# A change to a kernel

A Trainium2 kernel in raw Bass. Each change is traced through the code before it is run; then its result is given, and at the end why.

## The inputs

From the reference program:

~~~python
kernel_name = 'mk_adaln_d1_jaxref_r4_e501ff'
_drawn_inputs = setup_inputs
def setup_inputs(seed: int=0):
    np.random.seed(seed)
    _w = jnp.asarray
    def _L0_attn_setup():
        import jax, jax.numpy as jnp
        import numpy as np
        N_HEAD = 16
        key = jax.random.key(seed)
        k1, k2, k3 = jax.random.split(key, 3)
        B, T, C = (4, 512, 512)
        x = jax.random.normal(k1, (B, T, C), dtype=jnp.float32)
        W_attn = jax.random.normal(k2, (3 * C, C), dtype=jnp.float32) * 0.02
        W_proj = jax.random.normal(k3, (C, C), dtype=jnp.float32) * 0.02
        return {'x': x, 'W_attn': W_attn, 'W_proj': W_proj}
    _L0_attn_in = _L0_attn_setup()
    def _L0_ffn_setup():
        import jax, jax.numpy as jnp
        import numpy as np
        B, P = (32, 64)
        DIMS = [512, 1024, 1024, 512]
        key = jax.random.key(seed)
        ks = jax.random.split(key, 7)
        def lin(k, fan_out, fan_in):
            s = 1.0 / np.sqrt(fan_in)
            return jax.random.uniform(k, (fan_out, fan_in), jnp.float32, -s, s)
        return {'classifier_input': jax.random.normal(ks[0], (B, P, DIMS[0]), jnp.float32), 'W1': lin(ks[1], DIMS[1], DIMS[0]), 'b1': jax.random.uniform(ks[2], (DIMS[1],), jnp.float32, -0.02, 0.02), 'W2': lin(ks[3], DIMS[2], DIMS[1]), 'b2': jax.random.uniform(ks[4], (DIMS[2],), jnp.float32, -0.02, 0.02), 'W3': lin(ks[5], DIMS[3], DIMS[2]), 'b3': jax.random.uniform(ks[6], (DIMS[3],), jnp.float32, -0.02, 0.02)}
    _L0_ffn_in = _L0_ffn_setup()
    _L0_c = _w((lambda *s: np.random.randn(*s).astype(np.float32) * 0.05)(8, 512))
    _L0_wmod = _w((lambda *s: np.random.randn(*s).astype(np.float32) * 0.05)(512, 6 * 512) * 512 ** (-0.5))
    _d = {'L0_attn_x': _L0_attn_in['x'], 'L0_attn_W_attn': _L0_attn_in['W_attn'], 'L0_attn_W_proj': _L0_attn_in['W_proj'], 'L0_ffn_W1': _L0_ffn_in['W1'], 'L0_ffn_b1': _L0_ffn_in['b1'], 'L0_ffn_W2': _L0_ffn_in['W2'], 'L0_ffn_b2': _L0_ffn_in['b2'], 'L0_ffn_W3': _L0_ffn_in['W3'], 'L0_ffn_b3': _L0_ffn_in['b3'], 'L0_c': _L0_c, 'L0_wmod': _L0_wmod}
    _x0 = _d['L0_attn_x']
    _d['L0_attn_x'] = jax.random.normal(jax.random.fold_in(jax.random.key(seed), 1), (8, 512, 512), dtype=_x0.dtype)
    del _x0
    return _d
def setup_inputs(seed=0):
    import zlib
    import numpy as np
    out = dict(_drawn_inputs(seed))
    spreads = {}
    factors = {'L0_attn_W_attn': 8.0,
     'L0_attn_W_proj': 8.0,
     'L0_ffn_W1': 10.56,
     'L0_ffn_b1': 64.0,
     'L0_ffn_b2': 64.0,
     'L0_ffn_b3': 63.723,
     'L0_ffn_W2': 2.973}
    for name, (base, spread) in spreads.items():
        noise = np.random.default_rng([zlib.crc32(name.encode()), seed]).standard_normal(out[name].shape)
        drawn = base * np.exp(spread * noise) if base else spread * noise
        out[name] = jnp.asarray(drawn.astype(out[name].dtype))
    for name, factor in factors.items():
        out[name] = (out[name] * factor).astype(out[name].dtype)
    return out
~~~

## The kernel

This version passes the check below. Parts that the changes do not touch are left out, as marked.

~~~python
from contextlib import ExitStack
import concourse.bass as bass
from concourse import mybir
F32 = mybir.dt.float32
F32R = mybir.dt.float32r
F16 = mybir.dt.float16
BF16 = mybir.dt.bfloat16
ALU = mybir.AluOpType
ACT = mybir.ActivationFunctionType
AX = mybir.AxisListType
P = 128
B, T, C = 8, 512, 512
H, D = 16, 32
F = 1024
NC_ = C // P
NF = F // P
NT = T // P
PAIRS = H // 2
GROUPS = H // 4
UNITS = 5
# ... lines 21 to 41 left out
def build(nc, x, wqkv_t, wproj_t, w1_t, b1_c, w2_t, b2_c, w3_t, b3, c_t, wmod, attn_dram, gate_dram, y_dram,
          y2_dram, x2_dram, out):
    with ExitStack() as ctx:
# ... lines 45 to 47 left out
        layer_program(nc, mem, x, wqkv_t, c_t, wmod, ident, mod_cols, attn_dram, gate_dram, y_dram, y2_dram, x2_dram,
                      wproj_t, w1_t, w2_t, w3_t, b1_c, b2_c, b3, out)
# ... lines 50 to 59 left out
def diagonals(bank, u, by_key):
    first = {t: col if by_key else col + P * t for u2, _, t, col in (BY_KEY if by_key else BY_QUERY) if u2 == u}
    if u in (0, 2):
        at = list(first.values())[0]
        return bank[:, at:at + P]
    if u == 4:
        at = 0 if by_key else P
        return bank[:].rearrange("p (h n) -> p h n", h=2)[:, :, at:at + P]
    at = min(first.values())
    return bank[:, at:at + 2 * P].rearrange("p (h n) -> p h n", h=2)
# ... lines 70 to 76 left out
NEXT_FROM = 4
# ... lines 78 to 85 left out
SLOT_ORDER = [(NEXT_FROM + i) % PAIRS for i in range(PAIRS)]
WORK = {p: [[] for _ in range(UNITS)] for p in SLOT_ORDER}
for i, p in enumerate(SLOT_ORDER):
    for j in range(PER_SLOT[i]):
        WORK[p][j * UNITS // PER_SLOT[i] if i else TURN_AT[j]].append(SEQUENCE[sum(PER_SLOT[:i]) + j])
CARRIED = [[item for item, at in zip(SEQUENCE[sum(PER_SLOT):], CARRIED_AT) if at == u] for u in range(UNITS)]
# ... lines 92 to 99 left out
def layer_program(nc, mem, x, wqkv_t, c_t, wmod, ident, mod_cols, attn_dram, gate_dram, y_dram, y2_dram, x2_dram,
                  wproj_t, w1_t, w2_t, w3_t, b1_c, b2_c, b3, out):
# ... lines 102 to 114 left out
    b1_cols = mem.sb("b1_cols", [P, NF])
    b2_cols = mem.sb("b2_cols", [P, NF])
    shift = mem.sb("mlp_shift", [P, NT])
    with ExitStack() as attention_ctx:
# ... lines 119 to 139 left out
        prob = amem.sb("prob", [P, UNITS, 512])
        with ExitStack() as wm_ctx:
            wm = Memory(nc, wm_ctx).sb("wmod_sb", [P, 2, NC_, C])
        prob_hi = amem.sb("prob_hi", [P, 2, UNITS, 512], F16)
        prob_lo = amem.sb("prob_lo", [P, 2, UNITS, 512], F16)
# ... lines 145 to 176 left out
    def lin_no(n, unit):
        return LIN * n + ORDER.index(unit)
    def w_block(tile, k):
        return tile[:, :, W_ORDER[k]:W_ORDER[k] + W_BLOCK]
    def w_part(part, k):
        first = W_ORDER[k]
        if first < 2 * C:
            return wqk[:, part, :, first:first + W_BLOCK]
        return wv[:, part, :, first - 2 * C:first - 2 * C + W_BLOCK]
    def w_ready(f):
        at = (f % 2) * C + f // 2 * P
        return 1 + max(k for k, first in enumerate(W_ORDER) if first <= at < first + W_BLOCK)
# ... lines 189 to 193 left out
    def lin_bank_of(unit):
        return lin_bank[ORDER.index(unit) % 2]
    def turn_bank_of(n, c):
        return score_bank[c - 2] if n == 0 and c >= 2 else lin_bank_of((TURN, c))
    def full_of(n, c):
        return o[:, c - 2].rearrange("p t n -> p (t n)") if n == 0 and c >= 2 else full[:, c % 2, :]
    def v_no(n, g, t):
        return V_UNITS * n + NT * g + t
    def v_before(g, t):
        place = ORDER.index((V, g, t))
        return max([NT * o[1] + o[2] + 1 for i, o in enumerate(ORDER[:place]) if o[0] == V and (place - i) % 2 == 0],
                   default=0)
    def unit_no(b, p, u):
        return PAIRS * UNITS * b + UNITS * p + u
    def behind(b, p, lag, first):
        if p < lag:
            return None if first else (b - 1, p - lag + PAIRS)
# ... lines 211 to 216 stand in the diff
        if p >= PAIRS:
            return []
        late = [(b, item) for item in CARRIED[u]] if p == NEXT_FROM else []
        if p >= NEXT_FROM and not more:
            return late
        return late + [(b + 1 if p >= NEXT_FROM else b, item) for item in WORK[p][u]]
    def before_first():
        return [item for p in range(NEXT_FROM, PAIRS) for step in WORK[p] for item in step]
    TAIL = 4
    def over_batches(engine, slot):
        for p in range(PAIRS):
            slot(0, p, True, True)
        for b in range(1, B - 1):
            for p in range(PAIRS):
                slot(b, p, False, True)
        for p in range(PAIRS + TAIL):
            slot(B - 1, p, False, False)
    class Released:
        def query_key_weights(self, engine):
            engine.wait_ge(lin_done, lin_no(B - 1, (QK, 2 * GROUPS - 1)) + 1)
        def unit_reached(self, engine, p, u):
            if p < PAIRS:
                engine.wait_ge(score_done, unit_no(B - 1, p, u) + 1)
            elif p < PAIRS + 2:
                engine.wait_ge(key_done, unit_no(B - 1, p - 2, u) + 1)
        def projections(self, engine):
            engine.wait_ge(lin_done, LIN * B)
# ... lines 244 to 248 left out
        def value_rest(self, engine):
            engine.wait_ge(v_split, V_CREDITS + V_UNITS * B)
        def key_scores(self, engine, pair):
            engine.wait_ge(key_done, unit_no(B - 1, pair, UNITS))
# ... lines 253 to 271 left out
    mlp_sync, mlp_pool, mlp_act, mlp_dve, mlp_pe = mlp(
        nc, mem, x, attn_dram, gate_dram, y_dram, y2_dram, x2_dram, wproj_t, w1_t, w2_t, w3_t, b1_c, b2_c, b3, ident,
        mod_cols, out, stats, mean_var, var_eps, rstd, minus_half, b1_cols, b2_cols, shift, Released())
    with nc.Block() as block:
        @block.sync
        def _(sp):
# ... lines 278 to 306 left out
                sp.dma_start(w_block(raw, k), wqkv_t.rearrange("(c p) n -> p c n", p=P)[:, :, first:first + W_BLOCK])\
                    .then_inc(raw_in[k], 16)
            for half in range(2):
                sp.wait_ge(mod_mm, half + 1)
                load_mod(sp, 2 + half)
            load_mod(sp, 4)
            for item in before_first():
                after_item(0, item)
            def slot(b, p, first, more):
                if p == 0 and more:
                    wait_apart(sp, lin_done, lin_no(b, (TURN, NC_ - 1)) + 1, (o_out[0], 16))
                    load_x(b + 1)
                for u in range(UNITS):
                    if first and (p, u) == (3, 0):
                        sp.wait_ge(gate_step, GATE_STEPS)
                        sp.dma_start(gate_dram.rearrange("b (g n) -> b g n", g=2), gates[:]).then_inc(gates_out, 16)
# ... lines 323 to 329 stand in the diff
                        sp.dma_start(attn_dram[done[0], :, cols].rearrange("(t p) n -> p t n", p=P),
                                     o[:, g % 2]).then_inc(o_out[g % 2], 16)
                    if u == 2 and not first and rows_on_sync(b, p):
                        n, q = behind(b, p, 1, first)
                        sp.wait_ge(turn_taken, 1 + PAIRS * n + q + 1)
                        for part in range(2):
                            sp.dma_start(max_rows_of(q, part), f32(max_rows[:, part, :])).then_inc(max_in[q], 16)
                    if not more:
                        early(p, u)
            early, mlp_rest = mlp_sync(sp)
            over_batches(sp, slot)
            mlp_rest()
        @block.gpsimd
        def _(pool):
            nc.gpsimd.memset(minus_half[:], -0.5).then_inc(consts, 1)
# ... lines 345 to 369 left out
            def low_part(n, item):
# ... lines 371 to 379 left out
                rest = full[:, ORDER.index((V, g, t)) % 2, 0:C // 2].rearrange("p (h d) -> p h d", d=D)
# ... lines 381 to 392 left out
            def slot(b, p, first, more):
# ... lines 394 to 405 left out
                for u in range(UNITS):
# ... lines 407 to 411 left out
                    done = behind(b, p, 4, first)
                    if u == 0 and done:
                        n, q = done
# ... lines 415 to 432 left out
        def _(act):
# ... lines 434 to 439 left out
            def modulate(n, c):
# ... lines 441 to 444 left out
                elif n:
# ... lines 446 to 451 left out
            def v_high_parts(n, g, t):
# ... lines 453 to 457 left out
                nc.scalar.copy(v[:, t, hs, 2 * D:3 * D], heads(full[:, ORDER.index((V, g, t)) % 2, 0:C // 2]))\
                    .then_inc(v_mid_ready, 1)
            def after_item(n, item, very_first=False):
# ... lines 461 to 472 left out
                elif item[0] == QK:
# ... lines 474 to 500 left out
            def slot(b, p, first, more):
                if first and p == 2:
                    act.wait_ge(mod_turned, 2)
                for u in range(UNITS):
# ... lines 505 to 512 left out
                    if key:
                        n, q = key
                        bank = key_bank[(UNITS * q + u) % 2]
# ... lines 516 to 520 left out
                        if u in LO_ON_DVE:
                            act.wait_ge(lo_dve, len(LO_ON_DVE) * (PAIRS * n + q) + LO_ON_DVE.index(u) + 1)
                        else:
                            act.wait_ge(lo_pool, len(LO_ON_POOL) * (PAIRS * n + q) + LO_ON_POOL.index(u) + 1)
# ... lines 525 to 527 left out
                    if u == 2 and turned and not rows_on_sync(b, p):
                        n, q = turned
                        act.wait_ge(turn_taken, 1 + PAIRS * n + q + 1)
                        for part in range(2):
                            act.dma_start(max_rows_of(q, part), f32(max_rows[:, part, :])).then_inc(max_in[q], 16)
# ... lines 533 to 540 left out
        def _(dve):
# ... lines 542 to 571 left out
            def v_rest(n, g, t):
# ... lines 573 to 576 left out
                rest = heads(full[:, ORDER.index((V, g, t)) % 2, 0:C // 2])
# ... lines 578 to 595 left out
            def take_columns(s):
                dve.wait_ge(mod_turned, s + 1)
                at = s * 2 * NC_ * B
                made = o_bank[:, at:at + 2 * NC_ * B].rearrange("p (j b) -> p j b", b=B)
# ... lines 600 to 602 left out
            def gate_part(g, i):
# ... lines 604 to 608 left out
                elif i == 1:
                    dve.wait_ge(gate_step, made + 1)
                    nc.vector.tensor_tensor(gates[:, g], gates[:, g], sign[:, g], ALU.mult).then_inc(gate_step, 1)
                elif i == 2:
# ... lines 613 to 647 left out
            def slot(b, p, first, more):
                for u in range(UNITS):
# ... lines 650 to 669 left out
                    if p < PAIRS:
                        bank = score_bank[(UNITS * p + u) % 2]
# ... lines 672 to 687 left out
                    if more and (p, u) in STATS_AT:
                        row_stats(b + 1, (STATS_AT.index((p, u)),))
# ... lines 690 to 692 left out
                    if more and (p, u) in NORM_AT:
                        normalise(b + 1, (NORM_AT.index((p, u)),))
# ... lines 695 to 700 left out
        def _(pe):
# ... lines 702 to 708 left out
            def qk_terms(n, f, c):
# ... lines 710 to 713 left out
                at = (f % 2) * C + (f // 2) * P
                for k, (wl, hl) in enumerate(TERMS):
                    mm = nc.tensor.matmul(lin_bank_of((QK, f))[:], wqk[:, wl, c, at:at + P], h[:, hl, c, :],
                                          start=(c == 0 and k == 0), stop=(c == NC_ - 1 and k == 2))
                return mm
            def v_terms(n, g, t, i):
                at = g * C // 2
                if isinstance(n, int) and n == 0 and i == 0:
                    pe.wait_ge(w_lo, 1 + W_ORDER.index(2 * C + at))
                for c in (2 * i, 2 * i + 1):
                    for k, (wl, hl) in enumerate(TERMS):
                        mm = nc.tensor.matmul(lin_bank_of((V, g, t))[:, 0:C // 2], h[:, hl, c, t * P:(t + 1) * P],
                                              wv[:, wl, c, at:at + C // 2],
                                              start=(c == 0 and k == 0), stop=(c == NC_ - 1 and k == 2))
                return mm
            def do_item(n, item):
                if n == 0 and item in (qk(0)[0], qk(1)[0]):
                    pe.wait_ge(lin_taken, LIN_CREDITS + item[1] + 1)
                elif (item[0] == TURN or item[-1] == 0) and not (n == 0 and item[0] == TURN):
# ... lines 733 to 735 left out
                elif item[0] == QK:
# ... lines 737 to 755 left out
            def mod_columns(s):
                for j in (SHIFT, SCALE):
                    pe.wait_ge(mod_row, 2 * s + j + 1)
                    for block in range(NC_):
                        at = ((s * 2 + j) * NC_ + block) * B
                        mm = nc.tensor.transpose(o_bank[:, at:at + B], mod_rows[:, s, j, block * P:(block + 1) * P],
# ... lines 762 to 782 left out
            def masks(b, p, u, key):
                if p < PAIRS:
                    bank = score_bank[(UNITS * p + u) % 2]
# ... lines 786 to 788 left out
                if key:
                    bank = key_bank[(UNITS * key[1] + u) % 2]
# ... lines 791 to 793 left out
            def scores_by_query(b, p, u):
                bank = score_bank[(UNITS * p + u) % 2]
# ... lines 796 to 799 left out
                for _, hh, t, col in (r for r in BY_QUERY if r[0] == u):
                    head, n = 2 * p + hh, P * (t + 1)
                    rows = stack[head // 4][0:3 * D, :, head % 4, :]
                    mm = nc.tensor.matmul(bank[:, col:col + n], rows[:, 0, t * P:(t + 1) * P], rows[:, 1, 0:n],
# ... lines 804 to 806 left out
            def scores_by_key(b, p, u):
                bank = key_bank[(UNITS * p + u) % 2]
                if u == 0:
                    pe.wait_ge(max_in[p], (64 if p == PAIRS - 1 else 32) + 32 * b)
                for _, hh, t, col in (r for r in BY_KEY if r[0] == u):
                    head, n = 2 * p + hh, T - P * t
                    rows = stack[head // 4][0:3 * D + 2, :, head % 4, :]
                    mm = nc.tensor.matmul(bank[:, col:col + n], rows[:, 1, t * P:(t + 1) * P], rows[:, 0, t * P:T],
# ... lines 815 to 817 left out
            def weighted_values(b, p, hh):
# ... lines 819 to 826 left out
                for i in range(NT):
                    for j in range(i + 1):
                        u, col = place[j]
                        at = col + P * (i - j)
                        for part, low in ((prob_hi, 0), (prob_lo, D)):
                            mm = nc.tensor.matmul(o_bank[:, i * VW + low:(i + 1) * VW], part[:, p % 2, u, at:at + P],
                                                  v[:, j, head, low:VW], start=(j == 0 and part is prob_hi),
                                                  stop=(j == i and part is prob_lo))
                mm.then_inc(pv_done, 1)
            def slot(b, p, first, more):
# ... lines 837 to 843 left out
                for u in range(UNITS):
# ... lines 845 to 859 left out
                    if u == 1 and turned:
                        n, q = turned
                        pe.wait_ge(score_taken, SCORE_CREDITS + unit_no(n, q, UNITS))
# ... lines 863 to 876 left out
HB = T // 2
# ... lines 878 to 884 left out
BLOCKS = ((0, 0), (0, 1), (1, 0), (1, 1))
# ... lines 886 to 903 left out
    if n == B - 1 and what in (Y21, Y12):
        what = Y21 + Y12 - what
    if layer(n) < CONTRACT:
        return 10 * n + 2 * what + bank
    return 10 * CONTRACT * B + 5 * (n - CONTRACT * B) + what
def p1_no(n, bank):
    return 2 * n + bank if layer(n) < CONTRACT else 2 * CONTRACT * B + n - CONTRACT * B
RELU_ORDER = (C11, C22, C21, C12)
def relu_no(n, block, m):
    return 16 * n + 4 * RELU_ORDER.index(block) + m
TURNED, PROJ, ROWS = "turned", "proj", "rows"
AUX_AT = {(0, 3): [(PROJ, 1, 2)], (1, 3): [(PROJ, 1, 3)],
          (2, 1): [(TURNED, 2, 0)], (2, 3): [(TURNED, 2, 1)], (3, 1): [(TURNED, 2, 2)], (3, 3): [(TURNED, 2, 3)],
          (5, 1): [(ROWS, 1, 0)], (5, 3): [(ROWS, 1, 1)], (6, 1): [(ROWS, 1, 2)],
          (6, 3): [(ROWS, 1, 3), (PROJ, 2, 0), (PROJ, 2, 1)]}
# ... lines 919 to 925 stand in the diff
    + [(MIDDLE, s, half) for s in (4, 0, 1, 2, 3, 6, 5) for half in range(2)] + [(CONTRACT, s) for s in range(STEPS)]
W_NO = {item: i for i, item in enumerate(W_NEED)}
SUMS_W1, SUMS_W2, SUMS_W3 = 4, 12, 16
def twins(mem, name, shape):
    with ExitStack() as whole_ctx:
        whole = Memory(mem.nc, whole_ctx).sb(f"{name}_whole", shape)
    return whole, mem.sb(name, shape, F32R)
def mlp(nc, mem, x, attn_dram, gate_dram, y_dram, y2_dram, x2_dram, wproj_t, w1_t, w2_t, w3_t, b1_c, b2_c, b3, ident,
        mod_cols, out, stats, mean_var, var_eps, rstd, minus_half, b1_cols, b2_cols, shift, released):
    middle_ctx, contract_ctx = ExitStack(), ExitStack()
    with middle_ctx:
        mmem = Memory(nc, middle_ctx)
        w2_pairs = {s: twins(mmem, f"w2_{s}", [P, 2, 4, 512]) for s in (1, 5, 2, 0, 4, 3, 6)}
        w2_whole, w2 = ({s: pair[i] for s, pair in w2_pairs.items()} for i in range(2))
        s3, s2, s4 = (mmem.sb(f"y_sum{i}", [P, 2, 512]) for i in (3, 2, 4))
# ... lines 941 to 957 left out
    at = mem.sb("attn_tiles", [P, NT, C])
# ... lines 959 to 985 left out
    aux_bank = mem.banks("aux", 2)
    acc["e"] = mem.banks("sum_e", 2)
    const_in, gb_in = mem.sem("const_in"), mem.sem("gb_in")
# ... lines 989 to 1019 left out
    def block(n, i):
        if layer(n) > EXPAND:
            return blk[i][:]
        rows, cols = BLOCKS[i]
        return h2[:, 2 * rows:2 * rows + 2, HB * cols:HB * cols + HB]
# ... lines 1025 to 1039 left out
    def part(tile, n, half):
# ... lines 1041 to 1045 left out
    def proj_aux(k, t):
        return AUX_NO[(PROJ, k, t)] + 1
# ... lines 1048 to 1054 left out
    def sync_side(sp):
        def load_at(k):
            if k:
                sp.wait_ge(aux_done, AUX_NO[(TURNED, k - 1, 3)] + 1)
            released.batch_output(sp, k)
            sp.dma_start(at[:], rows_of(attn_dram, k)).then_inc(at_in, 16)
# ... lines 1061 to 1080 left out
        def load_block(n, i):
# ... lines 1082 to 1088 left out
            elif i >= 2:
# ... lines 1090 to 1099 left out
        def store_sum(n, s):
            sp.wait_ge(y_sum, 4 * (n - B) + SUM_OPS.index(s) + 1)
            src = {2: s3, 4: u2, 1: s2, 6: s4}[s]
            sp.dma_start(y_view(y2_dram, n - B, s), src[:]).then_inc(y2_out[s], 16)
        def load_late(n, s):
# ... lines 1105 to 1107 left out
            elif s in (0, 5):
                sp.wait_ge(op_sum, sum_no(n - 1, 3) + 1)
                sp.wait_ge(op_ready, op_no(n - 1, {0: 0, 5: 6}[s]) + 1)
            elif s == 6:
# ... lines 1112 to 1117 left out
        def store_x2(k):
            sp.wait_ge(x2_ready, NT * (k + 1))
            sp.dma_start(rows_of(x2_dram, k), xt[:, k % 2]).then_inc(x2_out[k % 2], 16)
        def load_at_tile(k, t):
            if k and t == 0:
                sp.wait_ge(aux_done, AUX_NO[(TURNED, k - 1, 3)] + 1)
            if t == 0:
                released.batch_output(sp, k)
            sp.dma_start(at[:, t], attn_dram[k, t * P:(t + 1) * P, :]).then_inc(at_in, 16)
        def load_x_tile(k, t):
            sp.dma_start(xt[:, k % 2, t], x[k, t * P:(t + 1) * P, :]).then_inc(x_in[k % 2], 16)
        def load_proj(c):
            sp.dma_start(wproj_whole[:, 1, c], wproj_t[c * P:(c + 1) * P, :]).then_inc(proj_in[c // 2], 16)
        def load_w1(i, c):
            dst = (w1_whole[0][:, 1], w1_whole[2][:, 0], w1_whole[5][:, 1], w1_whole[3][:, 1])[i]
            k_half, m_half = ((0, 0), (0, 1), (1, 1), (1, 0))[i]
# ... lines 1134 to 1176 stand in the diff
            if k == B - 1:
                load_block(B, 0)
                load_block(B, 1)
            if k + 2 < B:
                load_x(k + 2)
                load_ga(k + 2)
            if n:
                store_block(n - 1, C12)
            if k == B - 2:
                sp.wait_ge(aux_done, proj_aux(B - 1, 3))
                sp.dma_start(w2_whole[0][:, 1], w_block(w2_t, 0, 0, 4, 512)).then_inc(w2_in[0], 16)
                sp.dma_start(w2_whole[1][:, 0], w_block(w2_t, 1, 0, 4, 512)).then_inc(w2_in[3], 16)
            if k + 3 < B:
                load_at(k + 3)
            if k + 3 == B:
                sp.wait_ge(aux_done, AUX_NO[(TURNED, B - 1, 3)] + 1)
# ... lines 1193 to 1204 left out
        def middle(n):
            last = n == CONTRACT * B - 1
            extra = X2_AT.get(n, ())
# ... lines 1208 to 1252 left out
            for k in X2_AT.get(n + 1, ())[:1]:
# ... lines 1254 to 1293 left out
        def rest():
# ... lines 1295 to 1302 left out
            released.outputs(sp)
# ... lines 1304 to 1321 left out
    def act_side(act):
        def turned_hi(k, c):
            no = AUX_NO[(TURNED, k, c)]
            act.wait_ge(aux_done, no + 1)
            nc.scalar.copy(turned[:, 0, c, :], aux_bank[no % 2][:]).then_inc(att_hi, 1)
        def normalise(k):
            act.wait_ge(minus_mean, k + 1)
            act.wait_ge(x2_ready, NT * (k + 1))
            if k:
                act.wait_ge(aux_done, AUX_NO[(ROWS, k - 1, 3)] + 1)
# ... lines 1332 to 1334 left out
        def modulate(k, c):
            no = AUX_NO[(ROWS, k, c)]
# ... lines 1337 to 1340 left out
            else:
                released.key_scores(act, PAIRS - 1)
# ... lines 1343 to 1345 left out
        def hi(n, s):
# ... lines 1347 to 1350 left out
            elif s in RAW_OPS:
# ... lines 1352 to 1355 left out
            elif s in TEMP_OPS:
# ... lines 1357 to 1363 left out
        def first_product(n):
            for half in halves(n):
                act.wait_ge(prod_done, done_no(n, 0, half) + 1)
                if n >= CONTRACT * B + 2:
                    act.wait_ge(add_done, 4 * (n - 2 - CONTRACT * B) + RELU_ORDER.index(C22) + 1)
                elif half == 0 and n > B:
                    act.wait_ge(y2_out[5], 16 * min(n - B, B))
                    act.wait_ge(y_sum, 4 * min(n - B, B) - 2)
                elif half == 0 and n:
                    act.wait_ge(y_out[C22], 16 * n)
                nc.scalar.copy(part(p1, n, half), bank_of(n, 0, half)[:]).then_inc(p1_done, 1)
        def relu(n, i):
            bias = (b1_cols, b2_cols)[layer(n)]
            for m in range(4):
                here = made[i][:, m // 2, m % 2 * HB:m % 2 * HB + HB]
                src = here
                if i == C11:
# ... lines 1381 to 1385 left out
                    elif m == 0 and n:
                        act.wait_ge(y_out[C11], 16 * n)
                    src = acc["a"][m // 2][:, m % 2 * HB:m % 2 * HB + HB]
                elif m % 2 == 0:
# ... lines 1390 to 1392 left out
        def proj_hi(half):
            act.wait_ge(proj_in[half], 32)
            c = 2 * half
            nc.scalar.copy(wproj[:, 0, c:c + 2], wproj_whole[:, 1, c:c + 2]).then_inc(w_hi, 1)
# ... lines 1397 to 1404 left out
        def w2_hi(s):
            for half in range(2):
# ... lines 1407 to 1412 left out
                elif s == 0:
                    act.wait_ge(w_sum, SUMS_W1 + 4)
                elif s == 1:
                    act.wait_ge(w_sum, SUMS_W2)
                elif s == 2:
                    act.wait_ge(w_ready, W_NO[(MIDDLE, 4, 1)] + 1)
                elif s == 3:
                    act.wait_ge(w2_in[4], 16)
                elif s == 6:
                    act.wait_ge(prod_done, done_no(B - 1, 5, 1) + 1)
                    src = w2_whole[5][:, 0, c]
                elif s == 5:
                    act.wait_ge(w_ready, W_NO[(MIDDLE, 6, 1)] + 1)
                nc.scalar.copy(w2[s][:, 0, c], src).then_inc(w_hi, 1)
        def w3_hi(s):
# ... lines 1428 to 1442 stand in the diff
        def rest():
            normalise(0)
            for c in range(NC_):
                modulate(0, c)
            released.low_probabilities(act)
            hi(0, 0)
            released.probabilities(act)
            for s in (1, 2):
                w1_hi(s)
            hi(0, 1)
            act.wait_ge(const_in, 32)
            for k in range(B):
                expand(k)
            for k in range(B):
                middle(B + k)
            for k in range(B):
                contract(2 * B + k)
        def expand(n):
# ... lines 1461 to 1477 left out
            for c in (0, 1):
                if k + 2 < B:
                    turned_hi(k + 2, c)
            hi(n, 5)
            for c in (2, 3):
                if k + 2 < B:
                    turned_hi(k + 2, c)
# ... lines 1485 to 1549 left out
    def dve_side(dve):
        def turned_lo(k, c):
            dve.wait_ge(att_hi, NC_ * k + c + 1)
            nc.vector.tensor_tensor(turned[:, 1, c, :], aux_bank[AUX_NO[(TURNED, k, c)] % 2][:],
                                    f32(turned[:, 0, c, :]), ALU.subtract).then_inc(att_lo, 1)
        def gate_rows(k, t):
            dve.wait_ge(aux_done, proj_aux(k, t))
            if t == 0:
                dve.wait_ge(ga_in[k % 2], 16 * (k // 2 + 1))
            if NT * k + t >= 2:
                dve.wait_ge(x2_ready, NT * k + t - 1)
            nc.vector.tensor_tensor(gated[:, t % 2], aux_bank[AUX_NO[(PROJ, k, t)] % 2][:], ga[:, k % 2], ALU.mult)\
                .then_inc(proj_taken, 1)
# ... lines 1563 to 1629 left out
        def lo(n, s):
            whole_value = op_whole(n, s)
            if layer(n) < CONTRACT:
                if s in RAW_OPS:
                    whole_value = block(n, RAW_OPS[s])
                elif s in TEMP_OPS:
                    whole_value = temp_view(n, TEMP_OPS[s])
            dve.wait_ge(op_hi, op_no(n, s) + 1)
            nc.vector.tensor_tensor(op(n, s)[:, 1], whole_value, f32(op(n, s)[:, 0]), ALU.subtract)\
                .then_inc(op_ready, 1)
        def buffer_free(n, i):
            if n >= CONTRACT * B + 2:
                dve.wait_ge(add_done, 4 * (n - 2 - CONTRACT * B) + RELU_ORDER.index(i) + 1)
            elif n > B:
# ... lines 1644 to 1650 left out
            elif n:
                dve.wait_ge(y_out[i], 16 * n)
        def second_sum(n):
            for half in halves(n):
# ... lines 1655 to 1658 left out
                nc.vector.tensor_tensor(part(u2, n, half), bank_of(n, 1, half)[:], part(p1, n, half), ALU.add)\
                    .then_inc(post_done, 1)
        def third_sum(n):
            for half in halves(n):
# ... lines 1663 to 1666 left out
                nc.vector.tensor_tensor(part(u3, n, half), bank_of(n, 2, half)[:], part(u2, n, half), ALU.add)\
                    .then_inc(post_done, 1)
        def make_c22(n):
            for half in halves(n):
                dve.wait_ge(prod_done, done_no(n, 4, half) + 1)
                dve.wait_ge(post_done, post_no(n, U3, half) + 1)
                nc.vector.tensor_tensor(part(p1, n, half), bank_of(n, 4, half)[:], part(u3, n, half), ALU.add)\
                    .then_inc(post_done, 1)
        def make_c21(n):
            for half in halves(n):
                dve.wait_ge(prod_done, done_no(n, 5, half) + 1)
                dve.wait_ge(post_done, post_no(n, Y22, half) + 1)
                nc.vector.tensor_tensor(part(u3, n, half), part(u3, n, half), bank_of(n, 5, half)[:], ALU.subtract)\
                    .then_inc(post_done, 1)
        def make_c12(n):
            for half in halves(n):
                dve.wait_ge(prod_done, done_no(n, 6, half) + 1)
                nc.vector.tensor_tensor(part(u2, n, half), part(u2, n, half), bank_of(n, 6, half)[:], ALU.add)\
                    .then_inc(post_done, 1)
        def proj_lo(half):
            c = 2 * half
            dve.wait_ge(w_hi, W_NO[("proj", half)] + 1)
            nc.vector.tensor_tensor(wproj[:, 1, c:c + 2], wproj_whole[:, 1, c:c + 2], f32(wproj[:, 0, c:c + 2]),
                                    ALU.subtract).then_inc(w_ready, 1)
        def w1_lo(s):
            dve.wait_ge(w_hi, W_NO[(EXPAND, s)] + 1)
            nc.vector.tensor_tensor(w1[s][:, 1], w1_whole[s][:, 1], f32(w1[s][:, 0]), ALU.subtract)\
                .then_inc(w_ready, 1)
        def w1_sum(step):
            a11, a12, a22, a21 = w1_whole[0][:, 1], w1_whole[2][:, 0], w1_whole[5][:, 1], w1_whole[3][:, 1]
            if step == 0:
                dve.wait_ge(w1_in[0], 32)
                dve.wait_ge(w1_in[1], 32)
                released.key_scores(dve, 1)
                nc.vector.tensor_tensor(w1_whole[2][:, 1], a11, a12, ALU.subtract).then_inc(w_sum, 1)
            elif step == 1:
                dve.wait_ge(w1_in[2], 32)
                released.key_scores(dve, 3)
                nc.vector.tensor_tensor(w1_whole[4][:, 1], a22, a12, ALU.add).then_inc(w_sum, 1)
            elif step == 2:
                dve.wait_ge(w_sum, 2)
                nc.vector.tensor_tensor(w1_whole[1][:, 1], w1_whole[4][:, 1], a11, ALU.subtract).then_inc(w_sum, 1)
            else:
                dve.wait_ge(w1_in[3], 32)
                dve.wait_ge(w_sum, 3)
                released.key_scores(dve, 5)
                nc.vector.tensor_tensor(w1_whole[6][:, 1], a21, w1_whole[1][:, 1], ALU.subtract).then_inc(w_sum, 1)
        def w2_sum(step, parts=(0, 1)):
# ... lines 1715 to 1725 left out
            elif step == 1:
# ... lines 1727 to 1731 left out
            elif step == 2:
# ... lines 1733 to 1737 left out
            else:
                dve.wait_ge(w2_in[3], 16)
                dve.wait_ge(w_sum, SUMS_W1 + 4)
                dve.wait_ge(aux_done, AUX_NO[(ROWS, B - 1, 3)] + 1)
# ... lines 1742 to 1762 left out
        def w2_lo(s, parts=(0, 1)):
            for half in parts:
                c = slice(2 * half, 2 * half + 2)
                value = {4: w2_whole[2][:, 0], 6: w2_whole[5][:, 0]}.get(s, w2_whole[s][:, 1])[:, c]
# ... lines 1767 to 1773 left out
        def gate(n, i):
            k = n - CONTRACT * B
            cols = HB * BLOCKS[i][1]
            rows = gb[:, k % 2, cols:cols + HB].unsqueeze(1).broadcast_to([P, 2, HB])
            dst = part(made[i], n, 0).rearrange("p (m n) -> p m n", n=HB)
# ... lines 1779 to 1782 left out
                buffer_free(n, C11)
                src = bank_of(n, 3, 0)[:].rearrange("p (m n) -> p m n", n=HB)
            else:
                dve.wait_ge(post_done, post_no(n, {C22: Y22, C21: Y21, C12: Y12}[i], 0) + 1)
            nc.vector.tensor_tensor(dst, src, rows, ALU.mult).then_inc(g_done, 1)
        def add_gated(n, i):
            k = n - CONTRACT * B
            if i == C11:
                dve.wait_ge(x2_in[k % 2], 16 * (k // 2 + 1))
            rows, cols = BLOCKS[i]
            dst = x2t[:, k % 2, 2 * rows:2 * rows + 2, HB * cols:HB * cols + HB]
            dve.wait_ge(g_done, 4 * k + RELU_ORDER.index(i) + 1)
            nc.vector.tensor_tensor(dst, dst, part(made[i], n, 0).rearrange("p (m n) -> p m n", n=HB), ALU.add)\
                .then_inc(add_done, 1)
        def rows(t):
            gate_rows(0, t)
# ... lines 1799 to 1836 stand in the diff
            for k in range(B):
                middle(B + k)
            for k in range(B):
                contract(2 * B + k)
            make_c12(CHUNKS - 1)
            gate(CHUNKS - 1, C12)
            add_gated(CHUNKS - 1, C12)
        def expand(n):
            k = n
# ... lines 1846 to 1852 stand in the diff
            lo(n, 1)
            third_op_sum(n)
            if rows:
                add_rows(k + 1, 0)
                gate_rows(k + 1, 1)
                row_stats(k + 1, 0)
                add_rows(k + 1, 1)
            if n == 0:
                w1_lo(2)
            lo(n, 2)
            if n == 0:
                w1_lo(3)
            if k == B - 2:
                w2_sum(0)
            if rows:
                gate_rows(k + 1, 2)
# ... lines 1869 to 1873 left out
            lo(n, 3)
# ... lines 1875 to 1877 left out
            if n == 0:
                w1_lo(4)
            if rows:
                row_stats(k + 1, 2)
                gate_rows(k + 1, 3)
            lo(n, 4)
            if rows:
                add_rows(k + 1, 3)
            if turn:
                turned_lo(k + 2, 0)
            if rows:
                row_stats(k + 1, 3)
                variance(k + 1)
            if turn:
                turned_lo(k + 2, 1)
            third_sum(n)
            if rows:
                minus_means(k + 1)
            if turn:
                turned_lo(k + 2, 2)
            if n == 0:
                w1_lo(5)
                w1_lo(6)
            lo(n, 5)
# ... lines 1902 to 1905 left out
            if turn:
                turned_lo(k + 2, 3)
            lo(n, 6)
# ... lines 1909 to 1916 left out
            lo(n + 1, 0)
            if last:
# ... lines 1919 to 1921 left out
                lo(n + 1, 1)
# ... lines 1923 to 1927 left out
        def middle(n):
            extra, last = X2_AT.get(n, ()), n == CONTRACT * B - 1
            if n > B:
                make_c12(n - 1)
                lo(n, 1)
                third_op_sum(n)
            lo(n, 2)
# ... lines 1935 to 1940 left out
            lo(n, 3)
# ... lines 1942 to 1944 left out
            lo(n, 4)
# ... lines 1946 to 1952 left out
            lo(n, 5)
            lo(n, 6)
# ... lines 1955 to 1963 left out
            lo(n + 1, 0)
# ... lines 1965 to 1973 left out
        def contract(n):
            first = n == CONTRACT * B
            if first:
                lo(n, 1)
# ... lines 1978 to 1981 left out
            lo(n, 2)
            if first:
                late_sums(n - 1, 0)
            lo(n, 3)
            if first:
                late_sums(n - 1, 1)
                lo(n, 4)
                w3_lo(5)
            second_sum(n)
            if not first:
                lo(n, 4)
            third_sum(n)
            lo(n, 5)
# ... lines 1995 to 1998 left out
            lo(n, 6)
# ... lines 2000 to 2002 left out
            if n + 1 < CHUNKS:
                lo(n + 1, 0)
# ... lines 2005 to 2007 left out
            if n + 1 < CHUNKS:
                lo(n + 1, 1)
        return early, rest
    def pe_side(pe):
        def aux_free(item):
            no = AUX_NO[item]
            if no < 2:
                released.projections_taken(pe)
                return
            kind, k, i = AUX[no - 2]
            taken = {TURNED: att_lo, PROJ: proj_taken, ROWS: rows_act}[kind]
            pe.wait_ge(taken, 4 * k + i + 1)
        def turn_attention(k, c):
            bank = aux_bank[AUX_NO[(TURNED, k, c)] % 2]
            if c == 0:
                pe.wait_ge(at_in, 16 * at_loads(k))
            aux_free((TURNED, k, c))
            for t in range(NT):
                mm = nc.tensor.transpose(bank[:, t * P:(t + 1) * P], at[:, t, c * P:(c + 1) * P], ident[:])
            mm.then_inc(aux_done, 1)
        def project_part(k, t, c):
            bank = aux_bank[AUX_NO[(PROJ, k, t)] % 2]
            if k == 0 and t == 0 and c % 2 == 0:
                pe.wait_ge(w_ready, W_NO[("proj", c // 2)] + 1)
            if t == 0:
                pe.wait_ge(att_lo, NC_ * k + c + 1)
            if c == 0:
                aux_free((PROJ, k, t))
            for i, (wl, dl) in enumerate(TERMS):
                mm = nc.tensor.matmul(bank[:], turned[:, dl, c, t * P:(t + 1) * P], wproj[:, wl, c, :],
                                      start=(c == 0 and i == 0), stop=(c == NC_ - 1 and i == 2))
            if c == NC_ - 1:
                mm.then_inc(aux_done, 1)
        def project(k, t):
            for c in range(NC_):
                project_part(k, t, c)
        def turn_rows(k, c):
            bank = aux_bank[AUX_NO[(ROWS, k, c)] % 2]
            if c == 0:
                pe.wait_ge(x_norm, NT * (k + 1))
            aux_free((ROWS, k, c))
# ... lines 2049 to 2051 left out
        def aux(item):
            kind, k, i = item
            {TURNED: turn_attention, PROJ: project, ROWS: turn_rows}[kind](k, i)
        def sum_free(n, s, half):
            if s == 0 and n:
                if layer(n) < CONTRACT:
                    pe.wait_ge(relu_done, relu_no(n - 1, C11, 2 * half + 1) + 1)
                elif n < CONTRACT * B + 2:
# ... lines 2060 to 2062 left out
            if s in (1, 2) and n:
# ... lines 2064 to 2066 left out
                elif n < CONTRACT * B + 2:
# ... lines 2068 to 2074 left out
        def product(n, s):
# ... lines 2076 to 2079 left out
            if n == 0 and s == 0:
                released.score_banks(pe)
            if n == 0 and s == 1:
                released.key_banks(pe)
            if n == 0 and s == 2:
                released.value_bank(pe)
                released.turn_bank(pe)
            data = op(n, s)
            for m in range(M_TILES[where]):
# ... lines 2089 to 2091 left out
                dst = bank_of(n, s, m // 2)[:, m % 2 * HB:m % 2 * HB + HB]
                for c in range(tiles):
                    for i, (wl, dl) in enumerate(TERMS):
                        begin = FRESH[s] and m % 2 == 0 and c == 0 and i == 0
                        end = c == tiles - 1 and i == 2
                        cols = slice(m * P, (m + 1) * P)
                        if where == CONTRACT:
                            mm = nc.tensor.matmul(dst, data[:, dl, c, cols], w3[s][:, wl, c, :],
                                                  start=begin, stop=end, skip_group_check=again)
                        else:
                            w = (w1, w2)[where][s]
                            mm = nc.tensor.matmul(dst, w[:, wl, c, cols], data[:, dl, c, :], start=begin, stop=end,
                                                  skip_group_check=again)
                if m % 2:
                    mm.then_inc(prod_done, 1)
                if where == EXPAND:
# ... lines 2108 to 2129 stand in the diff
                    product(n, s)
        return early, rest
    return sync_side, pool_side, act_side, dve_side, pe_side
def kernel(L0_attn_x, L0_attn_W_attn, L0_attn_W_proj, L0_ffn_W1, L0_ffn_b1, L0_ffn_W2, L0_ffn_b2, L0_ffn_W3,
           L0_ffn_b3, L0_c, L0_wmod):
    import numpy as np
    import concourse.bacc as bacc
    from concourse.bass_utils import run_bass_kernel_spmd
    arrays = {
        "x": L0_attn_x, "wqkv_t": np.asarray(L0_attn_W_attn).T, "wproj_t": np.asarray(L0_attn_W_proj).T,
        "w1_t": np.asarray(L0_ffn_W1).T, "b1_c": np.asarray(L0_ffn_b1).reshape(NF, P).T,
        "w2_t": np.asarray(L0_ffn_W2).T, "b2_c": np.asarray(L0_ffn_b2).reshape(NF, P).T,
        "w3_t": np.asarray(L0_ffn_W3).T, "b3": np.asarray(L0_ffn_b3).reshape(1, C),
        "c_t": np.asarray(L0_c).T, "wmod": L0_wmod,
    }
    arrays = {k: np.ascontiguousarray(a) for k, a in arrays.items()}
# ... lines 2146 to 2157 left out
~~~

## The check

Each version is built for the chip and then run in the instruction-level simulator with its race detector on. The run must end, and the outputs must be finite and agree with the reference within bounds. A version can fail by a data race, a semaphore race, a deadlock, NaN or inf, wrong values, a read of memory that it has not written, or a refusal by the build. The simulator fills memory that was never written with NaN and refuses most reads of bytes that still belong to an earlier tile.

## Change 1, to the kernel above

~~~diff
--- before.py
+++ after.py
@@ -211,6 +211,8 @@
         return (b, p - lag) if p - lag < PAIRS else None
     def rows_on_sync(b, p):
         return b == B - 1 and NEXT_FROM < p <= PAIRS
+    def store_unit(b, p):
+        return 3 if b == B - 1 and p > NEXT_FROM else 1
     def max_rows_of(q, part):
         return f32(stack[q // 2][3 * D + part:3 * D + part + 1, 0, 2 * (q % 2):2 * (q % 2) + 2, :])
     def work(b, p, u, more):
@@ -323,7 +325,7 @@
                     for n, item in work(b, p, u, more):
                         after_item(n, item)
                     done = behind(b, p, 4, first)
-                    if u == 1 and done and done[1] % 2:
+                    if u == store_unit(b, p) and done and done[1] % 2:
                         g = done[1] // 2
                         wait_apart(sp, o_scaled, SCALED_CREDITS + PAIRS * done[0] + done[1] + 1, (o_out[0], 16))
                         cols = slice(g * P, (g + 1) * P)
@@ -919,7 +921,10 @@
 def aux_at(k, s, m):
     return [(kind, k + ahead, i) for kind, ahead, i in AUX_AT.get((s, m), []) if k + ahead < B]
 AUX_FIRST = [(TURNED, 0, i) for i in range(4)] + [(PROJ, 0, i) for i in range(4)] + [(TURNED, 1, i) for i in range(4)] \
-    + [(ROWS, 0, i) for i in range(4)] + [(PROJ, 1, 0), (PROJ, 1, 1)]
+    + [(PROJ, 1, 0)] + [(ROWS, 0, i) for i in range(4)] + [(PROJ, 1, 1)]
+ROWS_FIRST = [(7, 3), (8, 1), (8, 3), (9, 0)]
+TURN_FIRST = [(5, 3), (5, 4), (6, 0), (6, 1)]
+PROJECT_FIRST = {(6, 4): (0,), **{(7, u): (1 + u,) for u in range(UNITS)}, **{(8, u): (6 + 2 * u, 7 + 2 * u) for u in range(UNITS)}}
 AUX = AUX_FIRST + [item for k in range(B) for s in range(STEPS) for m in range(4) for item in aux_at(k, s, m)]
 AUX_NO = {item: i for i, item in enumerate(AUX)}
 W_NEED = [("proj", 0), ("proj", 1)] + [(EXPAND, s) for s in range(STEPS)] \
@@ -1134,43 +1139,39 @@
             rows = (2 * k_half + c) * P
             sp.dma_start(dst[:, c], w1_t[rows:rows + P, 512 * m_half:512 * m_half + 512]).then_inc(w1_in[i], 16)
         def early(p, u):
-            if p >= 3:
-                released.unit_reached(sp, p, u)
-            if (p, u) == (3, 2):
+            if p < NEXT_FROM or (p, u) < (NEXT_FROM, 3):
+                return
+            released.unit_reached(sp, p, u)
+            at = UNITS * (p - NEXT_FROM) + u - 3
+            if at == 0:
                 released.query_key_weights(sp)
-            if p == 3 and u >= 2:
-                load_proj(u - 2)
-            if (p, u) == (4, 0):
-                load_proj(3)
-            if p == 4 and u:
-                load_at_tile(0, u - 1)
-            if (p, u) == (5, 0):
-                released.projections(sp)
-            if p == 5 and u < NT:
-                load_x_tile(0, u)
-            if (p, u) == (5, 4):
+            if at < 4:
+                load_at_tile(0, at)
+            elif at < 8:
+                load_proj(at - 4)
+            elif at < 12:
+                if at == 8:
+                    released.projections(sp)
+                load_x_tile(0, at - 8)
+            elif at == 12:
                 released.query_key_parts(sp)
                 load_ga(0)
-            if (p, u) == (6, 0):
-                released.value_rest(sp)
-            if p == 6 and u < 4:
-                load_w1(u // 2, u % 2)
-            if (p, u) == (6, 4):
-                released.key_scores(sp, 3)
-            if (p, u) in ((6, 4), (7, 0)):
-                load_w1(2, p - 6)
-            if (p, u) in ((7, 1), (7, 2)):
-                load_w1(3, u - 1)
-            if (p, u) in ((7, 3), (7, 4), (8, 0), (8, 1)):
-                load_at_tile(1, 2 * (p - 7) + (u - 3 if p == 7 else u))
-            if (p, u) == (8, 2):
+            elif at < 15:
+                load_w1(0, at - 13)
+            elif at < 19:
+                load_at_tile(1, at - 15)
+            elif at == 19:
                 load_ga(1)
-            if (p, u) == (8, 3):
-                sp.dma_start(b1_cols[:], b1_c).then_inc(const_in, 16)
-                sp.dma_start(b2_cols[:], b2_c).then_inc(const_in, 16)
-            if p == 9 and u < NT:
-                load_x_tile(1, u)
-            if (p, u) == (10, 0):
+            elif at < 26:
+                if at == 20:
+                    released.value_rest(sp)
+                    released.key_scores(sp, 3)
+                    sp.dma_start(b1_cols[:], b1_c).then_inc(const_in, 16)
+                    sp.dma_start(b2_cols[:], b2_c).then_inc(const_in, 16)
+                load_w1(1 + (at - 20) // 2, (at - 20) % 2)
+            elif at < 30:
+                load_x_tile(1, at - 26)
+            elif at == 30:
                 store_x2(0)
         def expand(n):
             k = n
@@ -1428,15 +1429,11 @@
             act.wait_ge(w_sum, SUMS_W3)
             nc.scalar.copy(w3[s][:, 0], w3_whole[s][:, 1]).then_inc(w_hi, 1)
         def early(p, u):
-            if (p, u) == (4, 3):
-                proj_hi(0)
-            if (p, u) == (5, 0):
-                proj_hi(1)
-            if p == 5 and u >= 2:
-                turned_hi(0, u - 2)
-            if (p, u) == (6, 0):
-                turned_hi(0, 3)
-            if (p, u) == (7, 4):
+            if (p, u) in TURN_FIRST:
+                turned_hi(0, TURN_FIRST.index((p, u)))
+            if p == 6 and u in (2, 3):
+                proj_hi(u - 2)
+            if (p, u) == (8, 4):
                 w1_hi(0)
             if p == 9 and u < NC_:
                 turned_hi(1, u)
@@ -1799,38 +1796,34 @@
             add_rows(0, t)
             row_stats(0, t)
         def early(p, u):
-            if (p, u) == (4, 4):
-                proj_lo(0)
-            if (p, u) == (5, 1):
-                proj_lo(1)
-            if p == 5 and u >= 2:
-                turned_lo(0, u - 2)
-            if (p, u) == (6, 0):
-                turned_lo(0, 3)
-            if (p, u) in ((6, 4), (7, 3), (8, 2), (9, 0)):
-                rows(((6, 4), (7, 3), (8, 2), (9, 0)).index((p, u)))
-            if (p, u) == (7, 1):
-                w1_sum(0)
-            if (p, u) == (8, 0):
-                w1_sum(1)
-            if (p, u) == (8, 3):
-                w1_sum(2)
-            if (p, u) == (9, 0):
+            if (p, u) in TURN_FIRST:
+                turned_lo(0, TURN_FIRST.index((p, u)))
+            if p == 6 and u in (2, 3):
+                proj_lo(u - 2)
+            if (p, u) in ROWS_FIRST:
+                rows(ROWS_FIRST.index((p, u)))
+            if (p, u) == ROWS_FIRST[-1]:
                 variance(0)
             if p == 9 and u < NC_:
                 turned_lo(1, u)
             if (p, u) == (9, 2):
                 minus_means(0)
             if (p, u) == (9, 4):
+                w1_sum(0)
                 w1_lo(0)
-            if (p, u) == (10, 0):
+            if (p, u) == (10, 1):
+                gate_rows(1, 0)
+            if (p, u) == (10, 2):
+                w1_sum(1)
+            if (p, u) == (10, 4):
+                w1_sum(2)
+            if (p, u) == (11, 0):
                 w1_sum(3)
-            if (p, u) == (10, 4):
-                w1_lo(1)
         def rest():
+            lo(0, 0)
             released.probabilities(dve)
             first_op_sum(0)
-            lo(0, 0)
+            w1_lo(1)
             released.outputs(dve)
             for k in range(B):
                 expand(k)
@@ -1846,7 +1839,7 @@
             rows, turn, last = k + 1 < B, k + 2 < B, k == B - 1
             if n:
                 make_c12(n - 1)
-            if rows:
+            if rows and n:
                 gate_rows(k + 1, 0)
             second_op_sum(n)
             sixth_op_sum(n)
@@ -2108,22 +2101,19 @@
                     for item in aux_at(n, s, m):
                         aux(item)
         def early(p, u):
-            if p == 5 and u >= 2:
-                aux((TURNED, 0, u - 2))
-            if (p, u) == (6, 0):
-                aux((TURNED, 0, 3))
-            if p in (6, 7, 8):
-                part = UNITS * (p - 6) + u
+            if (p, u) in TURN_FIRST:
+                aux((TURNED, 0, TURN_FIRST.index((p, u))))
+            for part in PROJECT_FIRST.get((p, u), ()):
                 project_part(0, part // NC_, part % NC_)
-            if (p, u) == (8, 4):
-                project_part(0, 3, 3)
             if p == 9 and u < NC_:
                 aux((TURNED, 1, u))
-            if (p, u) == (10, 4):
+            if (p, u) == (10, 0):
+                aux((PROJ, 1, 0))
+            if (p, u) == (10, 2):
                 for c in range(NC_):
                     aux((ROWS, 0, c))
-            if p == 11 and u in (1, 3):
-                aux((PROJ, 1, u // 2))
+            if (p, u) == (10, 4):
+                aux((PROJ, 1, 1))
         def rest():
             for n in range(CHUNKS):
                 for s in range(STEPS):
~~~

### Trace

**Step 1. Hunks in order.**
- `store_unit` moves the attention store (sync, `o`, `o_out`) to u=3 for b=7, p>4.
- `AUX_FIRST` puts (PROJ,1,0) ahead of the ROWS 0 items (`aux_bank`, `aux_done` numbers). `ROWS_FIRST`, `TURN_FIRST` and `PROJECT_FIRST` are new tables.
- Sync `early`: load order becomes at(0), proj, x(0), ga(0), w1(0), at(1), ga(1), constants plus w1(1..3), x(1), store.
- Act `early`: `turned_hi`, `proj_hi` and `w1_hi(0)` move.
- DVE `early` and `rest`: `w1_sum(0..3)`, `gate_rows(1,0)`, `w1_lo(1)` and `lo(0,0)` move. `expand` drops `gate_rows(1,0)` for n=0.
- PE `early`: transposes, projection parts and ROWS move.

**Step 2. Attention store.** With `done = behind(b, p, 4, first)`, the odd pairs 1, 3, 5, 7 of batch 7 are stored at p=5, 7, 9, 11, u=3. Each pair is still stored once. Can the wait on `o_scaled` block rows that PE needs? Rows for q are issued at (q+1, 2), and key scores lag by two slots. At (7,3) the wait is for pair 3, whose rows act issued at p=4, so no cycle follows.

**Step 3. Aux numbering.** TURNED 0 takes 0–3, PROJ 0 takes 4–7, TURNED 1 takes 8–11, PROJ(1,0) takes 12, ROWS 0 takes 13–16 and PROJ(1,1) takes 17. PE issues: (5,3)–(6,1) the transposes; (6,4) part 0; p=7 parts 1–5; p=8 parts 6–15; p=9 TURNED 1; (10,0) PROJ(1,0); (10,2) ROWS; (10,4) PROJ(1,1). The order matches the list.

**Step 4. Do the aux bank credits form a cycle?** PROJ(0,0) finishes with part 3 at (7,2), before `rows(0)` at (7,3). Part 8 at (8,1) needs `proj_taken` 1, given at (7,3). Part 12 at (8,3) needs 2, given at (8,1). TURNED(1,1) needs PROJ(0,3) taken, which `rows(3)` gives at (9,0). PROJ(1,0) needs `att_lo` 8 in all, from (9,3). ROWS(0,1), number 14, needs item 12 taken: `gate_rows(1,0)` on DVE at (10,1). ROWS(0,2) needs act's `modulate(0,0)` in its `rest`. The printed act `early` has nothing after p=9, and `normalise(0)` needs `minus_means(0)` at (9,2). No cycle shows in the printed lines.

**Step 5. Sync loads.** `at` is 0 at (4,3), 4 at (5,2), 8 at (6,1), 12 at (7,0), 13 at (7,1), 15 at (7,3), 20 at (8,3), 26 at (9,4) and 30 at (10,3). `proj_hi(0)` at (6,2) follows `load_proj(0..1)` at (5,2) and (5,3); `proj_hi(1)` at (6,3) follows (5,4) and (6,0). The x(0) tiles arrive from (6,1) to (6,4) and ga(0) from (7,0), before `rows(0)`. All four at(1) loads precede (9,0). The w1(1) loads at (8,3) and (8,4) precede `w1_sum(0)` at (9,4).

**Step 6. Does w1(0) now land too early?** `load_w1(0, ...)` at (7,1) comes before `released.value_rest(sp)`, which used to precede it and now stands at `at == 20`. The wait matters only if `w1_whole[0]` lies over what `v_split` frees. The allocation lines and part of `Released` are left out, so this stays open.

**Step 7. `lo(0, 0)` before `released.probabilities(dve)`.** `lo` waits `op_hi`, which act gives in `hi(0, 0)` after `released.low_probabilities(act)`. Whether op(0,0)[:,1] lies only in bytes that this wait frees is not printed. It stays open too.

**Step 8. Weight counters.** `w_hi` runs proj 0, proj 1, EXPAND 0, then 1 and 2 in act's `rest`. `w_ready` runs proj_lo 0, 1, `w1_lo(0)` at (9,4), `w1_lo(1)` in `rest`, `w1_lo(2)` in `expand(0)`. Numbers agree with `W_NEED`. The `w_sum` steps still run 0, 1, 2, 3.

**Step 9. What do the sums read, now that they stand later?** `a11` is `w1_whole[0][:, 1]`. Step 0 computes a11 − a12 and step 2 computes `w1_whole[4][:, 1]` − a11. Before, steps 0, 1 and 2 ran at (7,1), (8,0) and (8,3), and `w1_lo(0)` at (9,4) came after all of them. Now (9,4) issues `w1_sum(0)` then `w1_lo(0)`, and `w1_sum(2)` comes at (10,4). Does `w1_lo(0)` destroy a11?

**Step 10. The bytes.** `w1_lo(0)` writes `w1[0][:, 1]`, the difference `w1_whole[0][:, 1]` − hi. `twins` allocates the whole tile inside `with ExitStack() as whole_ctx`, leaves that context, and then calls `mem.sb(name, shape, F32R)` with the same shape and 4-byte width. Bass frees a tensor when its context exits. The helper's only evident purpose is to make the second tile take the released address. The layout agrees: the raw value sits in half 1, hi goes to `w1[s][:, 0]`, and the low part replaces the raw value in half 1 in place. `Memory.sb` itself is not printed, but the printed `twins` points to the same bytes.

**Step 11. Consequence by value.** After (9,4), half 1 holds a11 − hi(a11), a rounding remainder. At (10,4) step 2 gives a22 + a12 − remainder in place of a22 + a12 − a11. Step 3 at (11,0) computes a21 minus that, so `w1_whole[6][:, 1]` is wrong as well. Both feed `w1[1]` and `w1[6]`, operands of the expand products for every batch. The error is about the size of a whole weight block, finite, and far above rounding.

**Step 12. Does anything reload or order this away?** `load_w1(0, ...)` runs once per c, at (7,1) and (7,2). Step 2 waits only `w_sum` 2, given by step 1 at (10,2). DVE is a strict FIFO, by the Trainium skill's PSUM page, and step 1 lies between the overwrite and the read, with a wait on its completion. The overwrite therefore precedes the read; this is a settled order with a wrong value, not a race. The bytes have been written, and reads and writes through both twin names already belong to the design, so a memory refusal is less likely.

**Step 13. Weighing.** The open questions of steps 6 and 7 rest on unseen layout. The overwritten a11 follows from `twins` and the DVE order on every schedule. The forecast is finite outputs that miss the reference.

Verdict before the run: it gives wrong values (chance of passing: 7 in 100).

### Result

The version read memory that it had not written, or went out of bounds.

~~~text
RuntimeError: Attempt to read data for sbuf tensor w1_0_whole (id: 97) accessed memory that's potentially conflicting with
  - w1_0 (line 37, 
~~~

## Trying a fix

Step 10 found it: the refused read of `w1_0_whole` is `a11` in `w1_sum(2)`, after `w1_lo(0)` wrote `w1_0` there. The message is cut at "(line 37, ". `w1_lo(0)` belongs after `w1_sum(3)`, whose `w_sum` wait covers that read.

~~~diff
--- before.py
+++ after.py
@@ -1811,5 +1811,4 @@
             if (p, u) == (9, 4):
                 w1_sum(0)
-                w1_lo(0)
             if (p, u) == (10, 1):
                 gate_rows(1, 0)
@@ -1820,4 +1819,5 @@
             if (p, u) == (11, 0):
                 w1_sum(3)
+                w1_lo(0)
         def rest():
             lo(0, 0)
~~~

`w1_sum(0)` and `w1_sum(2)` now read `a11` before its low part replaces it, and `w_ready` still counts proj 0, proj 1, EXPAND 0, EXPAND 1. No printed early wait needs EXPAND 0. The risk is a hidden second fault: `load_w1(0, c)` now precedes `released.value_rest(sp)`, and the left-out waits of `w1_hi` must hold `w1_hi(2)` behind the later `w1_sum(1)`. Passing is more likely than not. Chance of passing: 77 in 100.

The patched version passed the check.

The run confirms that `w1_lo(0)` at (9,4) was the fault; the patched version passed here and was not run on a chip. The patch cures it. The low part also falls behind the waits of `w1_sum(3)` on `w1_in[3]` and key scores; directly after `w1_sum(2)` would also keep that read first.

## Why change 1 failed

The rule is the check's: it refuses most reads of bytes that still belong to another tile, this one among them. The aliasing comes from the code, where `twins` releases the whole tile before it allocates its twin. In the kernel before the change, `w1_sum(2)` at (8,3) preceded `w1_lo(0)` at (9,4).

On a chip (not run) the code's order would put the low remainder in place of a11, so the sums in `w1_whole[1]` and `w1_whole[6]` would be wrong.

The trace in hindsight. Steps 9 to 11 found the real cause. Step 12 went wrong: "reads and writes through both twin names already belong to the design, so a memory refusal is less likely". That assumed the checker looks only at whether the bytes are written. It also follows which tile they belong to: once `w1_0` has written half 1, a read of that half as `w1_0_whole` is a read of another tile's data. The design's reads, such as `w1_lo` taking `w1_whole[s][:, 1]`, come before or with the overwrite of that half. The refusal stops the run before any value is compared, so step 13 should have ranked it first.

The order in step 12 holds: it rests not on FIFO alone but also on step 1, which lies between the overwrite and the read and whose completion is waited for, and the Trainium skill's Vector page says that a semaphore or one intervening Vector instruction removes the stale read. Steps 6 and 7 stayed open: the patched version keeps the early w1(0) load and the moved `lo(0, 0)`, and passed.

To carry over. When a change moves an in-place overwrite or a read across it, list every later read of the overwritten bytes through the old name of the aliased pair; this checker refuses most such reads as another tile's data before any wrong value is compared.
